# Mamba block, two routed mixture-of-experts passes and gated squared-ReLU attention

A Trainium2 kernel in Tile, and a series of changes to it. Each change is traced through the code, then its result is given.

Eight sequences are handled in four groups of two, and each round of the last loop interleaves up to three generator lanes: `mamba` for one group, an expert pass plus attention for the group before it, and a second expert pass plus the store for the group before that. An expert pass normalises its rows, picks two experts per row, scatters the rows into a DRAM buffer sorted into blocks of 128, sends each block through the weights of its expert and gathers the weighted results back into the residual. TensorE does projections and transposes into PSUM tiles, VectorE does scans and routing arithmetic, ScalarE does activations, and GpSimd issues the scatters and gathers. Dependences between engines follow from the recorded accesses to each tile in code order. Tags such as `mm`, `gu`, `dn` and `xn` are shared between lanes, so their slots are granted in the order in which the interleaved code first writes the tiles.

## The inputs

The reference program's inputs, by name, type and shape:

~~~text
L0_attn_a_x: float32 [8, 256, 128]
L0_attn_a_norm_scale: float32 [128]
L0_attn_a_in_w: float32 [128, 512]
L0_attn_a_in_b: float32 [512]
L0_attn_a_conv_w: float32 [4, 256]
L0_attn_a_conv_b: float32 [256]
L0_attn_a_xproj_w: float32 [256, 96]
L0_attn_a_dt_w: float32 [64, 256]
L0_attn_a_dt_b: float32 [256]
L0_attn_a_A_log: float32 [256, 16]
L0_attn_a_D: float32 [256]
L0_attn_a_out_w: float32 [256, 128]
L0_attn_a_out_b: float32 [128]
L0_attn_b_W_uv: float32 [128, 640]
L0_attn_b_b_uv: float32 [640]
L0_attn_b_gamma: float32 [2, 128]
L0_attn_b_beta: float32 [2, 128]
L0_attn_b_W_out: float32 [256, 128]
L0_attn_b_b_out: float32 [128]
L0_ffn_router_w: float32 [128, 8]
L0_ffn_w_gate: float32 [8, 128, 352]
L0_ffn_w_up: float32 [8, 128, 352]
L0_ffn_w_down: float32 [8, 352, 128]
~~~

## The kernel

This version passes the check below.

~~~python
from contextlib import ExitStack
import concourse.bass as bass
import concourse.tile as tile
from concourse import mybir
from concourse.masks import make_identity
from concourse._compat import with_exitstack
FP = mybir.dt.float32
AF = mybir.ActivationFunctionType
ALU = mybir.AluOpType
AX = mybir.AxisListType
PSUM = bass.MemoryType.PSUM
DRAM = bass.MemoryType.DRAM
@with_exitstack
def kernel_body(
    ctx: ExitStack,
    tc: tile.TileContext,
    x: bass.AP,
    norm_scale: bass.AP,
    in_w: bass.AP,
    in_b: bass.AP,
    conv_w: bass.AP,
    conv_b: bass.AP,
    xproj_w: bass.AP,
    dt_w: bass.AP,
    dt_b: bass.AP,
    A_log: bass.AP,
    D: bass.AP,
    out_w: bass.AP,
    out_b: bass.AP,
    W_uv: bass.AP,
    b_uv: bass.AP,
    gamma: bass.AP,
    beta: bass.AP,
    W_out: bass.AP,
    b_out: bass.AP,
    router_w: bass.AP,
    w_gate: bass.AP,
    w_up: bass.AP,
    w_down: bass.AP,
    out: bass.AP,
):
    nc = tc.nc
    P = 128
    B, T, H = x.shape
    I = out_w.shape[0]
    N = A_log.shape[1]
    R = dt_w.shape[0]
    K = conv_w.shape[0]
    E, _, F = w_gate.shape
    NI = I // P
    GB = 2
    G = GB * T
    NG = B // GB
    NT = G // P
    NC = 4
    XW = R + 2 * N
    FC = [(f, min(P, F - f)) for f in range(0, F, P)]
    NF = len(FC)
    EW = 2 * F + NF * H
    TOP = 2
    NB = (TOP * G - E) // P + E
    SE = W_out.shape[0]
    NE = SE // P
    LN_EPS = 1e-5
    RMS_EPS = 1e-6
    const = ctx.enter_context(tc.tile_pool(name="const", bufs=1))
    resid = ctx.enter_context(tc.tile_pool(name="resid", bufs=NG))
    norm = ctx.enter_context(tc.tile_pool(name="norm", bufs=4))
    mam = ctx.enter_context(tc.tile_pool(name="mam", bufs=1))
    scan = ctx.enter_context(tc.tile_pool(name="scan", bufs=2))
    ffn = ctx.enter_context(tc.tile_pool(name="ffn", bufs=2))
    small = ctx.enter_context(tc.tile_pool(name="small", bufs=3))
    att = ctx.enter_context(tc.tile_pool(name="att", bufs=1))
    dram = ctx.enter_context(tc.tile_pool(name="dram", bufs=2, space=DRAM))
    ps_mm = ctx.enter_context(tc.tile_pool(name="ps_mm", bufs=2, space=PSUM))
    ps_y = ctx.enter_context(tc.tile_pool(name="ps_y", bufs=1, space=PSUM))
    ps_gu = ctx.enter_context(tc.tile_pool(name="ps_gu", bufs=3, space=PSUM))
    ps_dn = ctx.enter_context(tc.tile_pool(name="ps_dn", bufs=1, space=PSUM))
    hbm = ctx.enter_context(tc.tile_pool(name="hbm", bufs=1, space=DRAM))
    def load_x(g):
        t = resid.tile([P, NT, H], FP, tag="x", name=f"x_{g}")
        nc.sync.dma_start(
            t, x[g * GB : (g + 1) * GB].rearrange("b (c p) h -> p (b c) h", p=P)
        )
        return t
    xs = [load_x(0)]
    rows = {}
    vecs = const.tile([32, P], FP, name="vecs")
    nc.vector.memset(vecs, 0.0)
    nrow = 0
    for name, src in (
        ("norm_scale", norm_scale.rearrange("(c p) -> c p", p=P)),
        ("in_b", in_b.rearrange("(c p) -> c p", p=P)),
        ("conv_w", conv_w.rearrange("k (c p) -> (k c) p", p=P)),
        ("conv_b", conv_b.rearrange("(c p) -> c p", p=P)),
        ("dt_b", dt_b.rearrange("(c p) -> c p", p=P)),
        ("D", D.rearrange("(c p) -> c p", p=P)),
        ("b_uv", b_uv.rearrange("(c p) -> c p", p=P)),
        ("gamma", gamma),
        ("beta", beta),
    ):
        n = src.shape[0]
        nc.scalar.dma_start(vecs[nrow : nrow + n, :], src)
        rows[name] = nrow
        nrow += n
    in_w_sb = const.tile([P, in_w.shape[1]], FP, name="in_w_sb")
    nc.sync.dma_start(in_w_sb, in_w)
    xproj_sb = const.tile([P, NI, XW], FP, name="xproj_sb")
    nc.scalar.dma_start(xproj_sb, xproj_w.rearrange("(c p) w -> p c w", p=P))
    dt_w_sb = const.tile([R, I], FP, name="dt_w_sb")
    nc.scalar.dma_start(dt_w_sb, dt_w)
    a_sb = const.tile([P, NI, N], FP, name="a_sb")
    nc.sync.dma_start(a_sb, A_log.rearrange("(c p) n -> p c n", p=P))
    out_w_sb = const.tile([P, NI, H], FP, name="out_w_sb")
    nc.sync.dma_start(out_w_sb, out_w.rearrange("(c p) h -> p c h", p=P))
    out_b_row = const.tile([1, H], FP, name="out_b_row")
    nc.sync.dma_start(out_b_row, out_b.rearrange("(o h) -> o h", o=1))
    xs += [load_x(g) for g in range(1, NG)]
    router_sb = const.tile([P, E], FP, name="router_sb")
    nc.gpsimd.dma_start(router_sb, router_w)
    we_sb = const.tile([P, E, EW], FP, name="we_sb")
    for h0 in range(0, E, E // 2):
        es = slice(h0, h0 + E // 2)
        nc.gpsimd.dma_start(we_sb[:, es, 0:F], w_gate[es].rearrange("e h f -> h e f"))
        nc.gpsimd.dma_start(we_sb[:, es, F : 2 * F], w_up[es].rearrange("e h f -> h e f"))
        for j, (f0, fn) in enumerate(FC):
            d0 = 2 * F + j * H
            nc.gpsimd.dma_start(
                we_sb[:fn, es, d0 : d0 + H],
                w_down[es, f0 : f0 + fn, :].rearrange("e f h -> f e h"),
            )
    we_flat = we_sb.rearrange("p e w -> p (e w)")
    wuv_sb = const.tile([P, W_uv.shape[1]], FP, name="wuv_sb")
    nc.gpsimd.dma_start(wuv_sb, W_uv)
    wout_sb = const.tile([P, NE, H], FP, name="wout_sb")
    nc.gpsimd.dma_start(wout_sb, W_out.rearrange("(c p) h -> p c h", p=P))
    b_v_row = const.tile([1, SE], FP, name="b_v_row")
    nc.gpsimd.dma_start(
        b_v_row, b_uv[SE : 2 * SE].rearrange("(o h) -> o h", o=1)
    )
    b_out_row = const.tile([1, H], FP, name="b_out_row")
    nc.gpsimd.dma_start(b_out_row, b_out.rearrange("(o h) -> o h", o=1))
    ident = const.tile([P, P], FP, name="ident")
    make_identity(nc, ident)
    ones_row = const.tile([1, P], FP, name="ones_row")
    nc.vector.memset(ones_row, 1.0)
    ln_eps = const.tile([P, 1], FP, name="ln_eps")
    nc.vector.memset(ln_eps, LN_EPS)
    rms_eps = const.tile([P, 1], FP, name="rms_eps")
    nc.vector.memset(rms_eps, RMS_EPS)
    zero = const.tile([P, 1], FP, name="zero")
    nc.vector.memset(zero, 0.0)
    rank = const.tile([P, NT, E], FP, name="rank")
    for e in range(E):
        nc.vector.memset(rank[:, :, e : e + 1], float(E - e))
    upper = const.tile([P, P], FP, name="upper")
    nc.gpsimd.memset(upper, 1.0)
    nc.gpsimd.affine_select(
        upper, upper, pattern=[[1, P]], compare_op=ALU.is_gt, fill=0.0,
        base=0, channel_multiplier=-1,
    )
    ones = const.tile([P, P], FP, name="ones")
    nc.vector.memset(ones, 1.0)
    again = const.tile([P, E, NT], FP, name="again")
    nc.vector.memset(again, 1.0)
    nc.vector.memset(again[:, :, 0:1], 0.0)
    full = const.tile([P, NT], FP, name="full")
    for k in range(NT):
        nc.vector.memset(full[:, k : k + 1], float(k * P))
    block_i = const.tile([1, NB], mybir.dt.int32, name="block_i")
    nc.gpsimd.iota(block_i, pattern=[[1, NB]], base=0, channel_multiplier=0)
    block_no = const.tile([1, NB], FP, name="block_no")
    nc.vector.tensor_copy(block_no, block_i)
    slots_in = [hbm.tile([NB * P, H], FP, name=f"slots_in{i}") for i in range(2)]
    slots_out = [hbm.tile([NB * P, H], FP, name=f"slots_out{i}") for i in range(2)]
    blank = const.tile([P, H], FP, name="blank")
    nc.gpsimd.memset(blank, 0.0)
    for d in slots_in:
        nc.sync.dma_start(
            d.rearrange("(b p) h -> p b h", p=P), blank.unsqueeze(1).to_broadcast([P, NB, H])
        )
    inner = [const.tile([P, NF * P], FP, name=f"inner{i}") for i in range(3)]
    turn = [0]
    for t in inner:
        nc.gpsimd.memset(t[:, F:], 0.0)
    cols_ps = ps_mm.tile([P, 512], FP, tag="mm", name="cols_ps")
    nc.tensor.transpose(cols_ps[:, :32], vecs, ident[:32, :32])
    cols = const.tile([P, 32], FP, name="cols")
    nc.vector.tensor_copy(cols, cols_ps[:, :32])
    def col(name, i=0):
        r = rows[name] + i
        return cols[:, r : r + 1]
    q_gb = const.tile([P, 2], FP, name="q_gb")
    nc.vector.tensor_scalar_mul(q_gb[:, 0:1], col("gamma", 0), 1.0 / T)
    nc.vector.tensor_scalar_mul(q_gb[:, 1:2], col("beta", 0), 1.0 / T)
    nc.scalar.activation(a_sb, a_sb, AF.Exp, bias=zero)
    nc.vector.tensor_scalar_mul(a_sb, a_sb, -1.0)
    def layernorm(xg, name):
        st = small.tile([P, NT, nc.vector.BN_STATS_DIM], FP, tag="st", name=f"st_{name}")
        mv = small.tile([P, NT, nc.vector.BN_AGGR_DIM], FP, tag="mv", name=f"mv_{name}")
        for t in range(NT):
            nc.vector.bn_stats(st[:, t, :], xg[:, t, :])
            nc.vector.bn_aggr(mv[:, t, :], st[:, t, :])
        rstd = small.tile([P, NT], FP, tag="rstd", name=f"rstd_{name}")
        nc.scalar.activation(rstd, mv[:, :, 1], AF.Sqrt, bias=ln_eps)
        nc.vector.reciprocal(rstd, rstd)
        xn = norm.tile([P, NT, H], FP, tag="xn", name=f"xn_{name}")
        for t in range(NT):
            nc.vector.tensor_scalar(
                xn[:, t, :], xg[:, t, :], mv[:, t, 0:1], rstd[:, t : t + 1],
                ALU.subtract, ALU.mult,
            )
        return xn
    def transposed(xn, name, scale=None):
        ps = ps_mm.tile([P, NT, P], FP, tag="mm", name=f"tp_{name}")
        for t in range(NT):
            nc.tensor.transpose(ps[:, t, :], xn[:, t, :], ident)
        xT = norm.tile([P, G], FP, tag="xT", name=f"xT_{name}", bufs=3)
        flat = ps.rearrange("p t q -> p (t q)")
        if scale is None:
            nc.scalar.copy(xT, flat)
        else:
            nc.scalar.mul(xT, flat, scale)
        return xT
    def project_back(xg, srcT, w_sb, bias_row, name):
        ps = ps_mm.tile([P, NT, H], FP, tag="mm", name=f"pb_{name}")
        for t in range(NT):
            nc.tensor.matmul(ps[:, t, :], lhsT=ones_row, rhs=bias_row, start=True, stop=False)
            for c in range(len(srcT)):
                nc.tensor.matmul(
                    ps[:, t, :], lhsT=srcT[c][:, t * P : (t + 1) * P], rhs=w_sb[:, c, :],
                    start=False, stop=(c == len(srcT) - 1),
                )
        nc.vector.tensor_add(xg, xg, ps)
    def mamba(g):
        xg = xs[g]
        xn = layernorm(xg, f"m{g}")
        ss = small.tile([P, NT], FP, tag="ss", name=f"ss_{g}")
        sq = mam.tile([P, H], FP, tag="rsq", name=f"rsq_{g}")
        for t in range(NT):
            nc.scalar.activation(
                sq, xn[:, t, :], AF.Square, accum_out=ss[:, t : t + 1]
            )
        rr = small.tile([P, NT], FP, tag="rr", name=f"rr_{g}")
        nc.scalar.activation(rr, ss, AF.Sqrt, bias=rms_eps, scale=1.0 / H)
        nc.vector.reciprocal(rr, rr)
        for t in range(NT):
            nc.vector.tensor_scalar_mul(xn[:, t, :], xn[:, t, :], rr[:, t : t + 1])
        xT = transposed(xn, f"m{g}", scale=col("norm_scale"))
        yield
        h = []
        for c in range(NI):
            ps = ps_mm.tile([P, G], FP, tag="mm", name=f"hid_{g}_{c}")
            nc.tensor.matmul(ps, lhsT=in_w_sb[:, c * P : (c + 1) * P], rhs=xT, start=True, stop=True)
            hp = mam.tile([P, GB, K - 1 + T], FP, tag="hp", name=f"hp_{g}_{c}")
            nc.gpsimd.memset(hp[:, :, 0 : K - 1], 0.0)
            nc.scalar.activation(
                hp[:, :, K - 1 :], ps.rearrange("p (b t) -> p b t", b=GB),
                AF.Identity, bias=col("in_b", c),
            )
            cv = mam.tile([P, GB, T], FP, tag="cv", name=f"cv_{g}_{c}")
            nc.vector.tensor_scalar_mul(cv, hp[:, :, 0:T], col("conv_w", c))
            for k in range(1, K):
                nc.vector.scalar_tensor_tensor(
                    cv, hp[:, :, k : k + T], col("conv_w", k * NI + c), cv,
                    ALU.mult, ALU.add,
                )
            hc = mam.tile([P, G], FP, tag=f"h{c}", name=f"h_{g}_{c}")
            nc.scalar.activation(
                hc, cv.rearrange("p b t -> p (b t)"), AF.Silu, bias=col("conv_b", c)
            )
            h.append(hc)
            yield
        gate = []
        for c in range(NI):
            ps = ps_mm.tile([P, G], FP, tag="mm", name=f"gat_{g}_{c}")
            w0 = I + c * P
            nc.tensor.matmul(ps, lhsT=in_w_sb[:, w0 : w0 + P], rhs=xT, start=True, stop=True)
            gc = mam.tile([P, G], FP, tag=f"g{c}", name=f"g_{g}_{c}")
            nc.scalar.activation(gc, ps, AF.Silu, bias=col("in_b", NI + c))
            gate.append(gc)
        ps = ps_mm.tile([P, G], FP, tag="mm", name=f"xpj_{g}")
        for c in range(NI):
            nc.tensor.matmul(ps[:XW, :], lhsT=xproj_sb[:, c, :], rhs=h[c], start=(c == 0), stop=(c == NI - 1))
        xpj = mam.tile([XW, G], FP, tag="xpj", name=f"xpj_sb_{g}")
        nc.vector.tensor_copy(xpj, ps[:XW, :])
        bc = dram.tile([2 * N, G], FP, tag="bc", name=f"bc_{g}")
        nc.sync.dma_start(bc, xpj[R:XW, :])
        yield
        delta, du = [], []
        for c in range(NI):
            ps = ps_mm.tile([P, G], FP, tag="mm", name=f"dt_{g}_{c}")
            nc.tensor.matmul(ps, lhsT=dt_w_sb[:, c * P : (c + 1) * P], rhs=xpj[:R, :], start=True, stop=True)
            dl = mam.tile([P, G], FP, tag=f"dl{c}", name=f"dl_{g}_{c}")
            ex = mam.tile([P, G], FP, tag="ex", name=f"ex_{g}_{c}")
            ww = mam.tile([P, G], FP, tag="ww", name=f"ww_{g}_{c}")
            nc.scalar.activation(ex, ps, AF.Abs, bias=col("dt_b", c))
            nc.vector.tensor_scalar(dl, ps, col("dt_b", c), 0.0, ALU.add, ALU.max)
            nc.scalar.activation(ex, ex, AF.Exp, bias=zero, scale=-1.0)
            nc.vector.tensor_scalar_add(ww, ex, 1.0)
            nc.vector.scalar_tensor_tensor(ex, ww, 1.0, ex, ALU.subtract, ALU.subtract)
            nc.scalar.activation(ww, ww, AF.Ln, bias=zero)
            nc.vector.tensor_sub(ww, ww, ex)
            nc.vector.tensor_add(dl, dl, ww)
            dc = mam.tile([P, G], FP, tag=f"du{c}", name=f"du_{g}_{c}")
            nc.vector.tensor_mul(dc, dl, h[c])
            delta.append(dl)
            du.append(dc)
            yield
        ys = [ps_y.tile([P, G], FP, tag=f"y{c}", name=f"y_{g}_{c}") for c in range(NI)]
        for q in range(N // NC):
            bt = scan.tile([P, NC, G], FP, tag="bt", name=f"bt_{g}_{q}")
            ct = scan.tile([P, NC, G], FP, tag="ct", name=f"ct_{g}_{q}")
            n0 = q * NC
            nc.sync.dma_start(bt, bc[n0 : n0 + NC, :].partition_broadcast(P))
            nc.sync.dma_start(ct, bc[N + n0 : N + n0 + NC, :].partition_broadcast(P))
            for c in range(NI):
                da = scan.tile([P, NC, G], FP, tag="da", name=f"da_{g}_{q}_{c}")
                for n in range(NC):
                    nc.scalar.activation(
                        da[:, n, :], delta[c], AF.Exp, bias=zero,
                        scale=a_sb[:, c, n0 + n : n0 + n + 1],
                    )
                st = scan.tile([P, NC, G], FP, tag="st", name=f"st_{g}_{q}_{c}")
                nc.vector.tensor_mul(
                    st, bt, du[c].unsqueeze(1).to_broadcast([P, NC, G])
                )
                for n in range(NC):
                    for b in range(GB):
                        s = slice(b * T, (b + 1) * T)
                        nc.vector.tensor_tensor_scan(
                            st[:, n, s], da[:, n, s], st[:, n, s], 0.0, ALU.mult, ALU.add
                        )
                nc.vector.tensor_mul(st, st, ct)
                for n in range(NC):
                    nc.tensor.matmul(
                        ys[c], lhsT=ident, rhs=st[:, n, :],
                        start=(n0 + n == 0), stop=(n0 + n == N - 1),
                    )
                yield
        for c in range(NI):
            nc.vector.scalar_tensor_tensor(du[c], h[c], col("D", c), ys[c], ALU.mult, ALU.add)
            nc.vector.tensor_mul(du[c], du[c], gate[c])
        project_back(xg, du, out_w_sb, out_b_row, f"m{g}")
        yield
    STEPS_MOE = 5 + NB // 4
    STEPS_SSM = 2 + NI + 1 + NI + NI * N // NC
    STOP = object()
    def moe(g, which):
        nm = f"{which}{g}"
        xg = xs[g]
        xn = layernorm(xg, nm)
        xT = transposed(xn, nm)
        lg = ps_mm.tile([P, NT, E], FP, tag="mm", name=f"lg_{nm}")
        for t in range(NT):
            nc.tensor.matmul(
                lg[:, t, :], lhsT=xT[:, t * P : (t + 1) * P], rhs=router_sb,
                start=True, stop=True,
            )
        def stile(tag, wide=True):
            shape = [P, NT, E] if wide else [P, NT]
            return small.tile(shape, FP, tag=tag, name=f"{tag}_{nm}")
        def wide(t):
            return t.unsqueeze(2).to_broadcast([P, NT, E])
        pr = stile("pr")
        mx = stile("mx", False)
        nc.vector.tensor_reduce(mx, lg, AX.X, ALU.max)
        nc.vector.tensor_tensor(pr, lg, wide(mx), ALU.subtract)
        nc.scalar.activation(pr, pr, AF.Exp, bias=zero)
        nc.vector.tensor_reduce(mx, pr, AX.X, ALU.add)
        nc.vector.reciprocal(mx, mx)
        nc.vector.tensor_mul(pr, pr, wide(mx))
        def pick(p, oh, tag):
            top = stile(f"top{tag}", False)
            first = stile("first", False)
            nc.vector.tensor_reduce(top, p, AX.X, ALU.max)
            nc.vector.tensor_tensor(oh, p, wide(top), ALU.is_equal)
            nc.vector.tensor_mul(oh, oh, rank)
            nc.vector.tensor_reduce(first, oh, AX.X, ALU.max)
            nc.vector.tensor_tensor(oh, oh, wide(first), ALU.is_equal)
            return top
        oh = small.tile([P, TOP, NT, E], FP, tag="oh", name=f"oh_{nm}")
        top1 = pick(pr, oh[:, 0], "1")
        nc.vector.scalar_tensor_tensor(pr, oh[:, 0], -4.0, pr, ALU.mult, ALU.add)
        top2 = pick(pr, oh[:, 1], "2")
        nc.vector.tensor_add(mx, top1, top2)
        nc.vector.reciprocal(mx, mx)
        nc.vector.tensor_mul(top1, top1, mx)
        nc.vector.tensor_mul(top2, top2, mx)
        yield
        mask = small.tile([P, E, NT], FP, tag="mask", name=f"mask_{nm}")
        nc.vector.tensor_add(mask.rearrange("p e t -> p t e"), oh[:, 0], oh[:, 1])
        runs = small.tile([P, E, NT], FP, tag="runs", name=f"runs_{nm}")
        flat = "p e t -> p (e t)"
        nc.vector.tensor_tensor_scan(
            runs.rearrange(flat), again.rearrange(flat), mask.rearrange(flat), 0.0, ALU.mult, ALU.add
        )
        earlier = small.tile([P, E, NT], FP, tag="earlier", name=f"earlier_{nm}")
        nc.vector.tensor_sub(earlier, runs, mask)
        pos = ps_mm.tile([P, E * NT + E], FP, tag="mm", name=f"pos_{nm}")
        nc.tensor.matmul(pos[:, 0 : E * NT], lhsT=upper, rhs=mask.rearrange(flat), start=True, stop=False)
        nc.tensor.matmul(pos[:, 0 : E * NT], lhsT=ones, rhs=earlier.rearrange(flat), start=False, stop=True)
        nc.tensor.matmul(pos[:, E * NT :], lhsT=ones, rhs=runs[:, :, NT - 1], start=True, stop=True)
        more = small.tile([P, E, NT], FP, tag="more", name=f"more_{nm}")
        nc.vector.tensor_tensor(
            more, pos[:, E * NT :].unsqueeze(2).to_broadcast([P, E, NT]),
            full.unsqueeze(1).to_broadcast([P, E, NT]), ALU.is_gt,
        )
        nblk = small.tile([P, E], FP, tag="nblk", name=f"nblk_{nm}")
        nc.vector.tensor_reduce(nblk, more, AX.X, ALU.add)
        ends = small.tile([P, E], FP, tag="ends", name=f"ends_{nm}")
        nc.vector.tensor_tensor_scan(ends, ones[:, 0:E], nblk, 0.0, ALU.mult, ALU.add)
        nc.vector.tensor_sub(nblk, ends, nblk)
        place = small.tile([P, E, NT], FP, tag="place", name=f"place_{nm}")
        nc.vector.scalar_tensor_tensor(
            place, nblk.unsqueeze(2).to_broadcast([P, E, NT]), float(P),
            pos[:, 0 : E * NT].rearrange("p (e t) -> p e t", e=E), ALU.mult, ALU.add,
        )
        for k in range(TOP):
            nc.vector.tensor_mul(oh[:, k], oh[:, k], place.rearrange("p e t -> p t e"))
        slot = small.tile([P, TOP, NT], mybir.dt.int32, tag="slot", name=f"slot_{nm}")
        slot_f = small.tile([P, TOP, NT], FP, tag="slot_f", name=f"slot_f_{nm}")
        nc.vector.tensor_reduce(slot_f, oh, AX.X, ALU.add)
        nc.vector.tensor_copy(slot, slot_f)
        past = small.tile([1, NB, E], FP, tag="past", name=f"past_{nm}")
        nc.vector.tensor_tensor(
            past, block_no.unsqueeze(2).to_broadcast([1, NB, E]),
            ends[0:1, :].unsqueeze(1).to_broadcast([1, NB, E]), ALU.is_ge,
        )
        owner = small.tile([1, NB], FP, tag="owner", name=f"owner_{nm}")
        nc.vector.tensor_reduce(owner, past, AX.X, ALU.add)
        where = small.tile([1, NB], mybir.dt.int32, tag="where", name=f"where_{nm}")
        nc.vector.tensor_scalar(where, owner, float(E - 1), float(EW), ALU.min, ALU.mult)
        di, do = slots_in["pr".index(which)], slots_out["pr".index(which)]
        sent = []
        for t in range(NT):
            for k in range(TOP):
                i = nc.gpsimd.indirect_dma_start(
                    out=di, out_offset=bass.IndirectOffsetOnAxis(ap=slot[:, k, t : t + 1], axis=0),
                    in_=xn[:, t, :], in_offset=None,
                )
                for s in sent:
                    tc.declare_no_dep(i.ins, s, reason="slots differ")
                sent.append(i.ins)
        yield
        BT = 4
        def gated(b, xT):
            at = nc.tensor.value_load(where[0:1, b : b + 1], min_val=0, max_val=(E - 1) * EW)
            gp = ps_gu.tile([P, F], FP, tag="gu", name=f"gp_{nm}_{b}")
            nc.tensor.matmul(gp, lhsT=xT, rhs=we_flat[:, bass.ds(at, F)], start=True, stop=True)
            sg = ffn.tile([P, F], FP, tag="sg", name=f"sg_{nm}_{b}")
            nc.scalar.activation(sg, gp, AF.Silu, bias=zero)
            up = ps_gu.tile([P, F], FP, tag="gu", name=f"up_{nm}_{b}")
            nc.tensor.matmul(up, lhsT=xT, rhs=we_flat[:, bass.ds(at + F, F)], start=True, stop=True)
            it = inner[turn[0] % len(inner)]
            turn[0] += 1
            nc.vector.tensor_mul(it[:, 0:F], up, sg)
            return b, at, it
        def down(ps, b, at, it):
            tp = ps_gu.tile([P, NF, P], FP, tag="gu", name=f"itp_{nm}_{b}")
            for j in range(NF):
                nc.tensor.transpose(tp[:, j, :], it[:, j * P : (j + 1) * P], ident)
            itT = ffn.tile([P, NF, P], FP, tag="itT", name=f"itT_{nm}_{b}")
            nc.scalar.copy(itT, tp)
            for j, (f0, fn) in enumerate(FC):
                nc.tensor.matmul(
                    ps[:, b % BT, :], lhsT=itT[:fn, j, :],
                    rhs=we_flat[:fn, bass.ds(at + 2 * F + j * H, H)],
                    start=(j == 0), stop=(j == NF - 1),
                )
        for b0 in range(0, NB, BT):
            n = min(BT, NB - b0)
            rows_of = slice(b0 * P, (b0 + n) * P)
            xb = ffn.tile([P, BT, H], FP, tag="xb", name=f"xb_{nm}_{b0}")
            nc.sync.dma_start(xb[:, 0:n, :], di[rows_of, :].rearrange("(b p) h -> p b h", p=P))
            ps = ps_mm.tile([P, BT, P], FP, tag="mm", name=f"xbp_{nm}_{b0}")
            for i in range(n):
                nc.tensor.transpose(ps[:, i, :], xb[:, i, :], ident)
            xbT = ffn.tile([P, BT, P], FP, tag="xbT", name=f"xbT_{nm}_{b0}")
            nc.scalar.copy(xbT[:, 0:n, :], ps[:, 0:n, :])
            ps = ps_dn.tile([P, BT, H], FP, tag="dn", name=f"dn_{nm}_{b0}")
            before = None
            for i in range(n):
                now = gated(b0 + i, xbT[:, i, :])
                if before is not None:
                    down(ps, *before)
                before = now
            down(ps, *before)
            yb = ffn.tile([P, BT, H], FP, tag="yb", name=f"yb_{nm}_{b0}")
            nc.vector.tensor_copy(yb[:, 0:n, :], ps[:, 0:n, :])
            nc.sync.dma_start(do[rows_of, :].rearrange("(b p) h -> p b h", p=P), yb[:, 0:n, :])
            yield
        for t in range(NT):
            for k, top in enumerate((top1, top2)):
                yk = ffn.tile([P, H], FP, tag=f"yk{k}", name=f"yk_{nm}_{t}_{k}")
                nc.gpsimd.indirect_dma_start(
                    out=yk, out_offset=None, in_=do,
                    in_offset=bass.IndirectOffsetOnAxis(ap=slot[:, k, t : t + 1], axis=0),
                )
                nc.vector.scalar_tensor_tensor(
                    xg[:, t, :], yk, top[:, t : t + 1], xg[:, t, :], ALU.mult, ALU.add
                )
        yield
    def attention(g):
        xg = xs[g]
        xT = transposed(layernorm(xg, f"a{g}"), f"a{g}")
        uT = []
        for c in range(NE):
            ps = ps_gu.tile([P, G], FP, tag="gu", name=f"u_{g}_{c}")
            nc.tensor.matmul(ps, lhsT=wuv_sb[:, c * P : (c + 1) * P], rhs=xT, start=True, stop=True)
            u = att.tile([P, G], FP, tag=f"u{c}", name=f"uT_{g}_{c}")
            nc.scalar.activation(u, ps, AF.Silu, bias=col("b_uv", c))
            uT.append(u)
        ps = ps_gu.tile([P, G], FP, tag="gu", name=f"base_{g}")
        nc.tensor.matmul(ps, lhsT=wuv_sb[:, 2 * SE : 2 * SE + P], rhs=xT, start=True, stop=True)
        base = att.tile([P, G], FP, tag="base", name=f"baseT_{g}")
        nc.scalar.activation(base, ps, AF.Silu, bias=col("b_uv", 2 * NE))
        qT = att.tile([P, G], FP, tag="q", name=f"qT_{g}")
        nc.vector.tensor_scalar(qT, base, q_gb[:, 0:1], q_gb[:, 1:2], ALU.mult, ALU.add)
        kT = att.tile([P, G], FP, tag="k", name=f"kT_{g}")
        nc.vector.tensor_scalar(kT, base, col("gamma", 1), col("beta", 1), ALU.mult, ALU.add)
        v = att.tile([P, NT, SE], FP, tag="v", name=f"v_{g}")
        for t0 in range(0, NT, 2):
            ps = ps_gu.tile([P, 2, SE], FP, tag="gu", name=f"v_{g}_{t0}")
            for i in range(2):
                t = t0 + i
                nc.tensor.matmul(ps[:, i, :], lhsT=ones_row, rhs=b_v_row, start=True, stop=False)
                nc.tensor.matmul(
                    ps[:, i, :], lhsT=xT[:, t * P : (t + 1) * P], rhs=wuv_sb[:, SE : 2 * SE],
                    start=False, stop=True,
                )
            nc.scalar.activation(v[:, t0 : t0 + 2, :], ps, AF.Silu, bias=zero)
        yield
        MC = T // P
        for b in range(GB):
            s = slice(b * T, (b + 1) * T)
            ps = ps_gu.tile([P, MC, T], FP, tag="gu", name=f"sc_{g}_{b}")
            for m in range(MC):
                k0 = b * T + m * P
                nc.tensor.matmul(ps[:, m, :], lhsT=kT[:, k0 : k0 + P], rhs=qT[:, s], start=True, stop=True)
            sq = att.tile([P, MC, T], FP, tag="sq", name=f"sq_{g}_{b}")
            nc.scalar.activation(sq, ps, AF.Relu, bias=zero)
            nc.vector.tensor_mul(sq, sq, sq)
            ps = ps_gu.tile([P, NE, T], FP, tag="gu", name=f"av_{g}_{b}")
            for c in range(NE):
                for m in range(MC):
                    nc.tensor.matmul(
                        ps[:, c, :], lhsT=v[:, b * MC + m, c * P : (c + 1) * P], rhs=sq[:, m, :],
                        start=(m == 0), stop=(m == MC - 1),
                    )
            for c in range(NE):
                nc.vector.tensor_mul(uT[c][:, s], uT[c][:, s], ps[:, c, :])
            yield
        project_back(xg, uT, wout_sb, b_out_row, f"a{g}")
        yield
    def first(g):
        yield from moe(g, "p")
        yield from attention(g)
    def second(g):
        yield from moe(g, "r")
        nc.sync.dma_start(
            out[g * GB : (g + 1) * GB].rearrange("b (c p) h -> p (b c) h", p=P), xs[g]
        )
        yield
    for r in range(NG + 2):
        lanes = []
        if r >= 2:
            lanes.append([second(r - 2), STEPS_MOE + 1])
        if 1 <= r <= NG:
            lanes.append([first(r - 1), STEPS_MOE + 2 + GB])
        if r < NG:
            lanes.append([mamba(r), STEPS_SSM])
        done = [0] * len(lanes)
        while any(l[0] for l in lanes):
            i = min((d / l[1], i) for i, (l, d) in enumerate(zip(lanes, done)) if l[0])[1]
            done[i] += 1
            if next(lanes[i][0], STOP) is STOP:
                lanes[i][0] = None
_INS = [
    'L0_attn_a_x', 'L0_attn_a_norm_scale', 'L0_attn_a_in_w', 'L0_attn_a_in_b',
    'L0_attn_a_conv_w', 'L0_attn_a_conv_b', 'L0_attn_a_xproj_w', 'L0_attn_a_dt_w',
    'L0_attn_a_dt_b', 'L0_attn_a_A_log', 'L0_attn_a_D', 'L0_attn_a_out_w',
    'L0_attn_a_out_b', 'L0_attn_b_W_uv', 'L0_attn_b_b_uv', 'L0_attn_b_gamma',
    'L0_attn_b_beta', 'L0_attn_b_W_out', 'L0_attn_b_b_out', 'L0_ffn_router_w',
    'L0_ffn_w_gate', 'L0_ffn_w_up', 'L0_ffn_w_down',
]
_OUTS = [((8, 256, 128), 'float32')]
def kernel(**inputs):
    import numpy as _np
    import concourse.bacc as _bacc
    import concourse.tile as _tile
    from concourse import mybir as _mybir
    from concourse.bass_utils import run_bass_kernel_spmd as _run
    nc = _bacc.Bacc("TRN2", target_bir_lowering=False, num_devices=1)
    arrays, args = {}, []
    for name in _INS:
        a = _np.ascontiguousarray(inputs[name])
        arrays[f"in_{name}_dram"] = a
        args.append(nc.dram_tensor(f"in_{name}_dram", a.shape, _mybir.dt.from_np(a.dtype), kind="ExternalInput").ap())
    for i, (shape, dtype) in enumerate(_OUTS):
        dt = _mybir.dt.from_np(_np.dtype(dtype))
        args.append(nc.dram_tensor(f"out_{i}_dram", shape, dt, kind="ExternalOutput").ap())
    with _tile.TileContext(nc) as tc:
        kernel_body(tc, *args)
    r = _run(nc, [arrays], core_ids=[0])
    got = tuple(r.results[0][f"out_{i}_dram"] for i in range(len(_OUTS)))
    return got[0]
~~~

## The check

Each version is built for the chip and then run in the instruction-level simulator with its race detector on. The run must end, and the outputs must be finite and agree with the reference within bounds. A version can fail by a data race (a PSUM bank conflict among them), a semaphore race, a deadlock, NaN or inf, wrong values, a read of memory that it has not written, or a refusal by the build. The simulator fills memory that was never written with NaN and refuses most reads of bytes that still belong to an earlier tile. Tile gives a tile its slot at its first write; tiles of one tag take their slots in the order in which the code first writes them, while other ready work may be reordered; a deadlock over slots is found when the kernel is built.

## Change 1, to the kernel above

~~~diff
--- before.py
+++ after.py
@@ -65,7 +65,7 @@
     RMS_EPS = 1e-6
     const = ctx.enter_context(tc.tile_pool(name="const", bufs=1))
     resid = ctx.enter_context(tc.tile_pool(name="resid", bufs=NG))
-    norm = ctx.enter_context(tc.tile_pool(name="norm", bufs=4))
+    norm = ctx.enter_context(tc.tile_pool(name="norm", bufs=2))
     mam = ctx.enter_context(tc.tile_pool(name="mam", bufs=1))
     scan = ctx.enter_context(tc.tile_pool(name="scan", bufs=2))
     ffn = ctx.enter_context(tc.tile_pool(name="ffn", bufs=2))
@@ -215,7 +215,7 @@
         ps = ps_mm.tile([P, NT, P], FP, tag="mm", name=f"tp_{name}")
         for t in range(NT):
             nc.tensor.transpose(ps[:, t, :], xn[:, t, :], ident)
-        xT = norm.tile([P, G], FP, tag="xT", name=f"xT_{name}", bufs=3)
+        xT = norm.tile([P, G], FP, tag="xT", name=f"xT_{name}")
         flat = ps.rearrange("p t q -> p (t q)")
         if scale is None:
             nc.scalar.copy(xT, flat)
@@ -343,7 +343,8 @@
             nc.vector.tensor_mul(du[c], du[c], gate[c])
         project_back(xg, du, out_w_sb, out_b_row, f"m{g}")
         yield
-    STEPS_MOE = 5 + NB // 4
+    turn = [0]
+    STEPS_MOE = 6 + NB // 2
     STEPS_SSM = 2 + NI + 1 + NI + NI * N // NC
     STOP = object()
     def moe(g, which):
@@ -431,7 +432,8 @@
         nc.vector.tensor_reduce(owner, past, AX.X, ALU.add)
         where = small.tile([1, NB], mybir.dt.int32, tag="where", name=f"where_{nm}")
         nc.vector.tensor_scalar(where, owner, float(E - 1), float(EW), ALU.min, ALU.mult)
-        di, do = slots_in["pr".index(which)], slots_out["pr".index(which)]
+        di, do = slots_in[turn[0] % 2], slots_out[turn[0] % 2]
+        turn[0] += 1
         sent = []
         for t in range(NT):
             for k in range(TOP):
@@ -443,53 +445,63 @@
                     tc.declare_no_dep(i.ins, s, reason="slots differ")
                 sent.append(i.ins)
         yield
+        xb = ffn.tile([P, NB, H], FP, tag="xb", name=f"xb_{nm}", bufs=1)
+        nc.sync.dma_start(xb, di.rearrange("(b p) h -> p b h", p=P))
         BT = 4
-        def gated(b, xT):
-            at = nc.tensor.value_load(where[0:1, b : b + 1], min_val=0, max_val=(E - 1) * EW)
-            gp = ps_gu.tile([P, F], FP, tag="gu", name=f"gp_{nm}_{b}")
-            nc.tensor.matmul(gp, lhsT=xT, rhs=we_flat[:, bass.ds(at, F)], start=True, stop=True)
-            sg = ffn.tile([P, F], FP, tag="sg", name=f"sg_{nm}_{b}")
-            nc.scalar.activation(sg, gp, AF.Silu, bias=zero)
-            up = ps_gu.tile([P, F], FP, tag="gu", name=f"up_{nm}_{b}")
-            nc.tensor.matmul(up, lhsT=xT, rhs=we_flat[:, bass.ds(at + F, F)], start=True, stop=True)
-            it = inner[turn[0] % len(inner)]
-            turn[0] += 1
-            nc.vector.tensor_mul(it[:, 0:F], up, sg)
-            return b, at, it
-        def down(ps, b, at, it):
+        xbT = {}
+        def turn_blocks(b0):
+            n = min(BT, NB - b0)
+            ps = ps_mm.tile([P, BT, P], FP, tag="mm", name=f"xbp_{nm}_{b0}")
+            for i in range(n):
+                nc.tensor.transpose(ps[:, i, :], xb[:, b0 + i, :], ident)
+            t = ffn.tile([P, BT, P], FP, tag="xbT", name=f"xbT_{nm}_{b0}")
+            nc.scalar.copy(t[:, 0:n, :], ps[:, 0:n, :])
+            for i in range(n):
+                xbT[b0 + i] = t[:, i, :]
+        dn = {}
+        def down(b, at, it):
             tp = ps_gu.tile([P, NF, P], FP, tag="gu", name=f"itp_{nm}_{b}")
             for j in range(NF):
                 nc.tensor.transpose(tp[:, j, :], it[:, j * P : (j + 1) * P], ident)
             itT = ffn.tile([P, NF, P], FP, tag="itT", name=f"itT_{nm}_{b}")
             nc.scalar.copy(itT, tp)
+            if b % BT == 0:
+                dn[b // BT] = ps_dn.tile([P, BT, H], FP, tag="dn", name=f"dn_{nm}_{b}")
+            ps = dn[b // BT]
             for j, (f0, fn) in enumerate(FC):
                 nc.tensor.matmul(
                     ps[:, b % BT, :], lhsT=itT[:fn, j, :],
                     rhs=we_flat[:fn, bass.ds(at + 2 * F + j * H, H)],
                     start=(j == 0), stop=(j == NF - 1),
                 )
-        for b0 in range(0, NB, BT):
-            n = min(BT, NB - b0)
-            rows_of = slice(b0 * P, (b0 + n) * P)
-            xb = ffn.tile([P, BT, H], FP, tag="xb", name=f"xb_{nm}_{b0}")
-            nc.sync.dma_start(xb[:, 0:n, :], di[rows_of, :].rearrange("(b p) h -> p b h", p=P))
-            ps = ps_mm.tile([P, BT, P], FP, tag="mm", name=f"xbp_{nm}_{b0}")
-            for i in range(n):
-                nc.tensor.transpose(ps[:, i, :], xb[:, i, :], ident)
-            xbT = ffn.tile([P, BT, P], FP, tag="xbT", name=f"xbT_{nm}_{b0}")
-            nc.scalar.copy(xbT[:, 0:n, :], ps[:, 0:n, :])
-            ps = ps_dn.tile([P, BT, H], FP, tag="dn", name=f"dn_{nm}_{b0}")
-            before = None
-            for i in range(n):
-                now = gated(b0 + i, xbT[:, i, :])
-                if before is not None:
-                    down(ps, *before)
-                before = now
-            down(ps, *before)
-            yb = ffn.tile([P, BT, H], FP, tag="yb", name=f"yb_{nm}_{b0}")
-            nc.vector.tensor_copy(yb[:, 0:n, :], ps[:, 0:n, :])
-            nc.sync.dma_start(do[rows_of, :].rearrange("(b p) h -> p b h", p=P), yb[:, 0:n, :])
-            yield
+            if b % BT == BT - 1 or b == NB - 1:
+                b0, n = b - b % BT, b % BT + 1
+                yb = ffn.tile([P, BT, H], FP, tag="yb", name=f"yb_{nm}_{b}")
+                nc.vector.tensor_copy(yb[:, 0:n, :], ps[:, 0:n, :])
+                nc.sync.dma_start(
+                    do[b0 * P : (b + 1) * P, :].rearrange("(b p) h -> p b h", p=P),
+                    yb[:, 0:n, :],
+                )
+        before = None
+        for b in range(NB):
+            if b % BT == 0:
+                turn_blocks(b)
+            at = nc.tensor.value_load(where[0:1, b : b + 1], min_val=0, max_val=(E - 1) * EW)
+            gp = ps_gu.tile([P, F], FP, tag="gu", name=f"gp_{nm}_{b}")
+            nc.tensor.matmul(gp, lhsT=xbT[b], rhs=we_flat[:, bass.ds(at, F)], start=True, stop=True)
+            sg = ffn.tile([P, F], FP, tag="sg", name=f"sg_{nm}_{b}")
+            nc.scalar.activation(sg, gp, AF.Silu, bias=zero)
+            up = ps_gu.tile([P, F], FP, tag="gu", name=f"up_{nm}_{b}")
+            nc.tensor.matmul(up, lhsT=xbT[b], rhs=we_flat[:, bass.ds(at + F, F)], start=True, stop=True)
+            it = inner[b % len(inner)]
+            nc.vector.tensor_mul(it[:, 0:F], up, sg)
+            if before is not None:
+                down(*before)
+            before = (b, at, it)
+            if b % 2:
+                yield
+        down(*before)
+        yield
         for t in range(NT):
             for k, top in enumerate((top1, top2)):
                 yk = ffn.tile([P, H], FP, tag=f"yk{k}", name=f"yk_{nm}_{t}_{k}")
~~~

The change gives `norm`'s `xn` and `xT` two slots each, loads all blocks of a `moe` call into one single-slot `xb`, yields every two blocks, and picks the slot buffers by `turn`. Two things are to be checked: whether every `xn` can get its slot while three lanes interleave, and whether the one `xb` slot can be released while both `moe` lanes share `mm` in code order.

The loop takes the lane with the smallest `d / l[1]`, so in round 2 `second(0)`, `first(1)` and `mamba(2)` each run step one before any runs step two. The `xn` tiles are first written in the order `xn_r0`, `xn_p1`, `xn_m2`, with two slots. The last readers of the first two are the scatters of step two, `in_=xn[:, t, :]`, whose offsets `slot` are computed from `pos`, a `mm` tile.

`tp_m2` is a `mm` tile too and precedes both `pos` tiles in code. It needs `xn_m2`, which needs a slot of `xn_r0` or `xn_p1`, which need a `pos`, which must follow `tp_m2`. The circle closes. `hp_2_0`, already memset, waits for `hid_2_0` out of `xT_m2`, so `hp_2_1` waits on the single `hp` slot.

The `xb` place is a second circle. `xb_r0` waits for `xb_p1`, whose last transposes write a `mm` tile behind `xbp_r0_0`, and `xbp_r0_0` reads `xb_r0`. Both loads follow the blocked scatters, so the `xn` circle is met first.

Verdict: it deadlocks.

Result: the version deadlocked.

~~~text
DeadlockException: Deadlock detected!
Tile hp_2_1_1811 (needed by I-1812, InstMemset from kernel.py::256) is waiting for a slot of tag 'hp' of pool 'mam' (bufs=1); all of that tag's slots are held by hp_2_0_1693.
Tile xn_m2_1611 (needed by I-1612, InstTensorScalarPtr from kernel.py::209) is waiting for a slot of tag 'xn' of pool 'norm' (bufs=2); all of that tag's slots are held by xn_p1_1553, xn_r0_1495.
If the tiles on a line above must be live at the same time, raise bufs= for their tag or give some of them another tag.
  line 615, in kernel: with _tile.TileContext(nc) as tc:
~~~

## Change 2, to the kernel above

~~~diff
--- before.py
+++ after.py
@@ -65,7 +65,7 @@
     RMS_EPS = 1e-6
     const = ctx.enter_context(tc.tile_pool(name="const", bufs=1))
     resid = ctx.enter_context(tc.tile_pool(name="resid", bufs=NG))
-    norm = ctx.enter_context(tc.tile_pool(name="norm", bufs=4))
+    norm = ctx.enter_context(tc.tile_pool(name="norm", bufs=2))
     mam = ctx.enter_context(tc.tile_pool(name="mam", bufs=1))
     scan = ctx.enter_context(tc.tile_pool(name="scan", bufs=2))
     ffn = ctx.enter_context(tc.tile_pool(name="ffn", bufs=2))
@@ -74,7 +74,7 @@
     dram = ctx.enter_context(tc.tile_pool(name="dram", bufs=2, space=DRAM))
     ps_mm = ctx.enter_context(tc.tile_pool(name="ps_mm", bufs=2, space=PSUM))
     ps_y = ctx.enter_context(tc.tile_pool(name="ps_y", bufs=1, space=PSUM))
-    ps_gu = ctx.enter_context(tc.tile_pool(name="ps_gu", bufs=3, space=PSUM))
+    ps_gu = ctx.enter_context(tc.tile_pool(name="ps_gu", bufs=4, space=PSUM))
     ps_dn = ctx.enter_context(tc.tile_pool(name="ps_dn", bufs=1, space=PSUM))
     hbm = ctx.enter_context(tc.tile_pool(name="hbm", bufs=1, space=DRAM))
     def load_x(g):
@@ -144,10 +144,8 @@
     make_identity(nc, ident)
     ones_row = const.tile([1, P], FP, name="ones_row")
     nc.vector.memset(ones_row, 1.0)
-    ln_eps = const.tile([P, 1], FP, name="ln_eps")
-    nc.vector.memset(ln_eps, LN_EPS)
-    rms_eps = const.tile([P, 1], FP, name="rms_eps")
-    nc.vector.memset(rms_eps, RMS_EPS)
+    half = const.tile([P, NT], FP, name="half")
+    nc.vector.memset(half, -0.5)
     zero = const.tile([P, 1], FP, name="zero")
     nc.vector.memset(zero, 0.0)
     rank = const.tile([P, NT, E], FP, name="rank")
@@ -183,6 +181,9 @@
     turn = [0]
     for t in inner:
         nc.gpsimd.memset(t[:, F:], 0.0)
+    decay = [const.tile([P, NC, GB, T], FP, name=f"decay{i}") for i in range(2)]
+    for t in decay:
+        nc.vector.memset(t[:, :, :, 0:1], 0.0)
     cols_ps = ps_mm.tile([P, 512], FP, tag="mm", name="cols_ps")
     nc.tensor.transpose(cols_ps[:, :32], vecs, ident[:32, :32])
     cols = const.tile([P, 32], FP, name="cols")
@@ -202,8 +203,8 @@
             nc.vector.bn_stats(st[:, t, :], xg[:, t, :])
             nc.vector.bn_aggr(mv[:, t, :], st[:, t, :])
         rstd = small.tile([P, NT], FP, tag="rstd", name=f"rstd_{name}")
-        nc.scalar.activation(rstd, mv[:, :, 1], AF.Sqrt, bias=ln_eps)
-        nc.vector.reciprocal(rstd, rstd)
+        nc.gpsimd.tensor_scalar(rstd, mv[:, :, 1], LN_EPS, None, ALU.add)
+        nc.gpsimd.tensor_tensor(rstd, rstd, half, ALU.pow)
         xn = norm.tile([P, NT, H], FP, tag="xn", name=f"xn_{name}")
         for t in range(NT):
             nc.vector.tensor_scalar(
@@ -242,8 +243,8 @@
                 sq, xn[:, t, :], AF.Square, accum_out=ss[:, t : t + 1]
             )
         rr = small.tile([P, NT], FP, tag="rr", name=f"rr_{g}")
-        nc.scalar.activation(rr, ss, AF.Sqrt, bias=rms_eps, scale=1.0 / H)
-        nc.vector.reciprocal(rr, rr)
+        nc.gpsimd.tensor_scalar(rr, ss, 1.0 / H, RMS_EPS, ALU.mult, ALU.add)
+        nc.gpsimd.tensor_tensor(rr, rr, half, ALU.pow)
         for t in range(NT):
             nc.vector.tensor_scalar_mul(xn[:, t, :], xn[:, t, :], rr[:, t : t + 1])
         xT = transposed(xn, f"m{g}", scale=col("norm_scale"))
@@ -307,39 +308,37 @@
             delta.append(dl)
             du.append(dc)
             yield
-        ys = [ps_y.tile([P, G], FP, tag=f"y{c}", name=f"y_{g}_{c}") for c in range(NI)]
-        for q in range(N // NC):
-            bt = scan.tile([P, NC, G], FP, tag="bt", name=f"bt_{g}_{q}")
-            ct = scan.tile([P, NC, G], FP, tag="ct", name=f"ct_{g}_{q}")
-            n0 = q * NC
-            nc.sync.dma_start(bt, bc[n0 : n0 + NC, :].partition_broadcast(P))
-            nc.sync.dma_start(ct, bc[N + n0 : N + n0 + NC, :].partition_broadcast(P))
-            for c in range(NI):
-                da = scan.tile([P, NC, G], FP, tag="da", name=f"da_{g}_{q}_{c}")
+        for c in range(NI):
+            y = ps_y.tile([P, G], FP, tag="y", name=f"y_{g}_{c}")
+            for q in range(N // NC):
+                bt = scan.tile([P, NC, G], FP, tag="bt", name=f"bt_{g}_{c}_{q}")
+                ct = scan.tile([P, NC, G], FP, tag="ct", name=f"ct_{g}_{c}_{q}")
+                n0 = q * NC
+                nc.sync.dma_start(bt, bc[n0 : n0 + NC, :].partition_broadcast(P))
+                nc.sync.dma_start(ct, bc[N + n0 : N + n0 + NC, :].partition_broadcast(P))
+                da = decay[q % 2]
+                dl = delta[c].rearrange("p (b t) -> p b t", b=GB)
                 for n in range(NC):
                     nc.scalar.activation(
-                        da[:, n, :], delta[c], AF.Exp, bias=zero,
+                        da[:, n, :, 1:], dl[:, :, 1:], AF.Exp, bias=zero,
                         scale=a_sb[:, c, n0 + n : n0 + n + 1],
                     )
-                st = scan.tile([P, NC, G], FP, tag="st", name=f"st_{g}_{q}_{c}")
+                st = scan.tile([P, NC, G], FP, tag="st", name=f"st_{g}_{c}_{q}")
                 nc.vector.tensor_mul(
                     st, bt, du[c].unsqueeze(1).to_broadcast([P, NC, G])
                 )
-                for n in range(NC):
-                    for b in range(GB):
-                        s = slice(b * T, (b + 1) * T)
-                        nc.vector.tensor_tensor_scan(
-                            st[:, n, s], da[:, n, s], st[:, n, s], 0.0, ALU.mult, ALU.add
-                        )
+                flat = st.rearrange("p n g -> p (n g)")
+                nc.vector.tensor_tensor_scan(
+                    flat, da.rearrange("p n b t -> p (n b t)"), flat, 0.0, ALU.mult, ALU.add
+                )
                 nc.vector.tensor_mul(st, st, ct)
                 for n in range(NC):
                     nc.tensor.matmul(
-                        ys[c], lhsT=ident, rhs=st[:, n, :],
+                        y, lhsT=ident, rhs=st[:, n, :],
                         start=(n0 + n == 0), stop=(n0 + n == N - 1),
                     )
                 yield
-        for c in range(NI):
-            nc.vector.scalar_tensor_tensor(du[c], h[c], col("D", c), ys[c], ALU.mult, ALU.add)
+            nc.vector.scalar_tensor_tensor(du[c], h[c], col("D", c), y, ALU.mult, ALU.add)
             nc.vector.tensor_mul(du[c], du[c], gate[c])
         project_back(xg, du, out_w_sb, out_b_row, f"m{g}")
         yield
~~~

The change cuts `xn` to two slots, moves both inverse square roots to `nc.gpsimd`, and merges the scans over preset `decay` buffers with one `y` tag and four `gu` slots. Two things are to be checked: whether every interleaved lane's `xn` gets a slot without waiting on later `mm` tiles, and whether `decay`'s zero columns restart the merged scan at each state and sequence.

In round 2 all three lanes start with `d` equal to 0, so the code runs step one of `second(0)`, `first(1)` and `mamba(2)` in that order. `layernorm` first writes `xn_r0`, `xn_p1` and then `xn_m2`, and `bufs=2` gives two slots. `xn_r0` and `xn_p1` stay live until the `indirect_dma_start` calls of step two, which take their offsets from `slot` and so from the `mm` tile `pos`. `transposed` for `mamba(2)` writes `tp_m2`, also `mm`, ahead of both `pos` tiles in code.

So `xn_m2` waits for a scatter, the scatter for its `pos`, `pos` for the first write of `tp_m2`, and `tp_m2` for `xn_m2`. `hp_2_0` has its memset but cannot finish without `xT_m2`, and `hp_2_1` waits for that one slot. Moving the roots to `nc.gpsimd` alters none of these waits.

`decay` is sound: column 0 of each of the `NC * GB` = 8 runs is 0 and activations write only `1:`, so each run restarts from its own first input. The build ends in a deadlock over `xn`.

Verdict: it deadlocks.

Result: the version deadlocked.

~~~text
DeadlockException: Deadlock detected!
Tile hp_2_1_1672 (needed by I-1673, InstMemset from kernel.py::257) is waiting for a slot of tag 'hp' of pool 'mam' (bufs=1); all of that tag's slots are held by hp_2_0_1550.
Tile xn_m2_1523 (needed by I-1524, InstTensorScalarPtr from kernel.py::210) is waiting for a slot of tag 'xn' of pool 'norm' (bufs=2); all of that tag's slots are held by xn_p1_1465, xn_r0_1407.
If the tiles on a line above must be live at the same time, raise bufs= for their tag or give some of them another tag.
  line 602, in kernel: with _tile.TileContext(nc) as tc:
~~~

## Change 3, to the kernel above

~~~diff
--- before.py
+++ after.py
@@ -431,7 +431,8 @@
         nc.vector.tensor_reduce(owner, past, AX.X, ALU.add)
         where = small.tile([1, NB], mybir.dt.int32, tag="where", name=f"where_{nm}")
         nc.vector.tensor_scalar(where, owner, float(E - 1), float(EW), ALU.min, ALU.mult)
-        di, do = slots_in["pr".index(which)], slots_out["pr".index(which)]
+        di, do = slots_in[turn[0] % 2], slots_out[turn[0] % 2]
+        turn[0] += 1
         sent = []
         for t in range(NT):
             for k in range(TOP):
~~~

The change picks each `moe` call's `slots_in` and `slots_out` by the parity of `turn`, which `gated` also advances, instead of by `which`. Two things are to be checked: whether two `moe` calls in flight together always draw opposite parities of `turn[0]`, and whether the extra increments leave every `inner` buffer unwritten between its `tensor_mul` in `gated` and its transposes in `down`.

`turn[0]` is read for the buffers in step two of `moe` and otherwise moves only in `gated`, from step three on. Where two `moe` lanes share a round, their lengths are `STEPS_MOE + 1` and `STEPS_MOE + 2 + GB`. After step one the longer lane, `first`, takes step two; its fraction 2/(`STEPS_MOE` + 4) then exceeds 1/(`STEPS_MOE` + 1), so `second` takes step two before any `gated` of that round. `mamba` never touches `turn`. The draws are k and k + 1, opposite parities. Rounds follow each other in code, and `slots_in` and `slots_out` are tracked tiles, so a later round's scatter waits for earlier loads. That wait points backwards, and no tile whose slot is granted again lives across rounds, so it closes no circle.

For `inner`, the code between `gated` of a block and its `down` holds at most one other `gated`. No draw and no `yield` lies between, so its index is the next of three and differs. `down(ps, *before)` empties the pipeline before each `yield`. A draw only skips a buffer with no pending reader in code order, and reuse waits for the earlier transposes.

Verdict: it passes the check.

Result: the version passed the check.

## Change 4, on top of change 3

~~~diff
--- before.py
+++ after.py
@@ -65,7 +65,7 @@
     RMS_EPS = 1e-6
     const = ctx.enter_context(tc.tile_pool(name="const", bufs=1))
     resid = ctx.enter_context(tc.tile_pool(name="resid", bufs=NG))
-    norm = ctx.enter_context(tc.tile_pool(name="norm", bufs=4))
+    norm = ctx.enter_context(tc.tile_pool(name="norm", bufs=2))
     mam = ctx.enter_context(tc.tile_pool(name="mam", bufs=1))
     scan = ctx.enter_context(tc.tile_pool(name="scan", bufs=2))
     ffn = ctx.enter_context(tc.tile_pool(name="ffn", bufs=2))
@@ -180,7 +180,6 @@
             d.rearrange("(b p) h -> p b h", p=P), blank.unsqueeze(1).to_broadcast([P, NB, H])
         )
     inner = [const.tile([P, NF * P], FP, name=f"inner{i}") for i in range(3)]
-    turn = [0]
     for t in inner:
         nc.gpsimd.memset(t[:, F:], 0.0)
     cols_ps = ps_mm.tile([P, 512], FP, tag="mm", name="cols_ps")
@@ -215,7 +214,7 @@
         ps = ps_mm.tile([P, NT, P], FP, tag="mm", name=f"tp_{name}")
         for t in range(NT):
             nc.tensor.transpose(ps[:, t, :], xn[:, t, :], ident)
-        xT = norm.tile([P, G], FP, tag="xT", name=f"xT_{name}", bufs=3)
+        xT = norm.tile([P, G], FP, tag="xT", name=f"xT_{name}")
         flat = ps.rearrange("p t q -> p (t q)")
         if scale is None:
             nc.scalar.copy(xT, flat)
@@ -343,7 +342,8 @@
             nc.vector.tensor_mul(du[c], du[c], gate[c])
         project_back(xg, du, out_w_sb, out_b_row, f"m{g}")
         yield
-    STEPS_MOE = 5 + NB // 4
+    turn = [0]
+    STEPS_MOE = 6 + NB // 2
     STEPS_SSM = 2 + NI + 1 + NI + NI * N // NC
     STOP = object()
     def moe(g, which):
@@ -444,53 +444,63 @@
                     tc.declare_no_dep(i.ins, s, reason="slots differ")
                 sent.append(i.ins)
         yield
+        xb = ffn.tile([P, NB, H], FP, tag="xb", name=f"xb_{nm}", bufs=1)
+        nc.sync.dma_start(xb, di.rearrange("(b p) h -> p b h", p=P))
         BT = 4
-        def gated(b, xT):
-            at = nc.tensor.value_load(where[0:1, b : b + 1], min_val=0, max_val=(E - 1) * EW)
-            gp = ps_gu.tile([P, F], FP, tag="gu", name=f"gp_{nm}_{b}")
-            nc.tensor.matmul(gp, lhsT=xT, rhs=we_flat[:, bass.ds(at, F)], start=True, stop=True)
-            sg = ffn.tile([P, F], FP, tag="sg", name=f"sg_{nm}_{b}")
-            nc.scalar.activation(sg, gp, AF.Silu, bias=zero)
-            up = ps_gu.tile([P, F], FP, tag="gu", name=f"up_{nm}_{b}")
-            nc.tensor.matmul(up, lhsT=xT, rhs=we_flat[:, bass.ds(at + F, F)], start=True, stop=True)
-            it = inner[turn[0] % len(inner)]
-            turn[0] += 1
-            nc.vector.tensor_mul(it[:, 0:F], up, sg)
-            return b, at, it
-        def down(ps, b, at, it):
+        xbT = {}
+        def turn_blocks(b0):
+            n = min(BT, NB - b0)
+            ps = ps_mm.tile([P, BT, P], FP, tag="mm", name=f"xbp_{nm}_{b0}")
+            for i in range(n):
+                nc.tensor.transpose(ps[:, i, :], xb[:, b0 + i, :], ident)
+            t = ffn.tile([P, BT, P], FP, tag="xbT", name=f"xbT_{nm}_{b0}")
+            nc.scalar.copy(t[:, 0:n, :], ps[:, 0:n, :])
+            for i in range(n):
+                xbT[b0 + i] = t[:, i, :]
+        dn = {}
+        def down(b, at, it):
             tp = ps_gu.tile([P, NF, P], FP, tag="gu", name=f"itp_{nm}_{b}")
             for j in range(NF):
                 nc.tensor.transpose(tp[:, j, :], it[:, j * P : (j + 1) * P], ident)
             itT = ffn.tile([P, NF, P], FP, tag="itT", name=f"itT_{nm}_{b}")
             nc.scalar.copy(itT, tp)
+            if b % BT == 0:
+                dn[b // BT] = ps_dn.tile([P, BT, H], FP, tag="dn", name=f"dn_{nm}_{b}")
+            ps = dn[b // BT]
             for j, (f0, fn) in enumerate(FC):
                 nc.tensor.matmul(
                     ps[:, b % BT, :], lhsT=itT[:fn, j, :],
                     rhs=we_flat[:fn, bass.ds(at + 2 * F + j * H, H)],
                     start=(j == 0), stop=(j == NF - 1),
                 )
-        for b0 in range(0, NB, BT):
-            n = min(BT, NB - b0)
-            rows_of = slice(b0 * P, (b0 + n) * P)
-            xb = ffn.tile([P, BT, H], FP, tag="xb", name=f"xb_{nm}_{b0}")
-            nc.sync.dma_start(xb[:, 0:n, :], di[rows_of, :].rearrange("(b p) h -> p b h", p=P))
-            ps = ps_mm.tile([P, BT, P], FP, tag="mm", name=f"xbp_{nm}_{b0}")
-            for i in range(n):
-                nc.tensor.transpose(ps[:, i, :], xb[:, i, :], ident)
-            xbT = ffn.tile([P, BT, P], FP, tag="xbT", name=f"xbT_{nm}_{b0}")
-            nc.scalar.copy(xbT[:, 0:n, :], ps[:, 0:n, :])
-            ps = ps_dn.tile([P, BT, H], FP, tag="dn", name=f"dn_{nm}_{b0}")
-            before = None
-            for i in range(n):
-                now = gated(b0 + i, xbT[:, i, :])
-                if before is not None:
-                    down(ps, *before)
-                before = now
-            down(ps, *before)
-            yb = ffn.tile([P, BT, H], FP, tag="yb", name=f"yb_{nm}_{b0}")
-            nc.vector.tensor_copy(yb[:, 0:n, :], ps[:, 0:n, :])
-            nc.sync.dma_start(do[rows_of, :].rearrange("(b p) h -> p b h", p=P), yb[:, 0:n, :])
-            yield
+            if b % BT == BT - 1 or b == NB - 1:
+                b0, n = b - b % BT, b % BT + 1
+                yb = ffn.tile([P, BT, H], FP, tag="yb", name=f"yb_{nm}_{b}")
+                nc.vector.tensor_copy(yb[:, 0:n, :], ps[:, 0:n, :])
+                nc.sync.dma_start(
+                    do[b0 * P : (b + 1) * P, :].rearrange("(b p) h -> p b h", p=P),
+                    yb[:, 0:n, :],
+                )
+        before = None
+        for b in range(NB):
+            if b % BT == 0:
+                turn_blocks(b)
+            at = nc.tensor.value_load(where[0:1, b : b + 1], min_val=0, max_val=(E - 1) * EW)
+            gp = ps_gu.tile([P, F], FP, tag="gu", name=f"gp_{nm}_{b}")
+            nc.tensor.matmul(gp, lhsT=xbT[b], rhs=we_flat[:, bass.ds(at, F)], start=True, stop=True)
+            sg = ffn.tile([P, F], FP, tag="sg", name=f"sg_{nm}_{b}")
+            nc.scalar.activation(sg, gp, AF.Silu, bias=zero)
+            up = ps_gu.tile([P, F], FP, tag="gu", name=f"up_{nm}_{b}")
+            nc.tensor.matmul(up, lhsT=xbT[b], rhs=we_flat[:, bass.ds(at + F, F)], start=True, stop=True)
+            it = inner[b % len(inner)]
+            nc.vector.tensor_mul(it[:, 0:F], up, sg)
+            if before is not None:
+                down(*before)
+            before = (b, at, it)
+            if b % 2:
+                yield
+        down(*before)
+        yield
         for t in range(NT):
             for k, top in enumerate((top1, top2)):
                 yk = ffn.tile([P, H], FP, tag=f"yk{k}", name=f"yk_{nm}_{t}_{k}")
~~~

The change cuts `xn` and `xT` to two slots, loads a `moe` call's blocks into one single-slot `xb`, carries the block pipeline across yields, and leaves `turn` to count calls only. Two things are to be checked: whether `xn`'s two slots suffice for three lanes' first steps, and whether the `xb` of one `moe` lane can be released before the other lane's blocks need theirs.

`norm` now has `bufs=2`, and round 2 holds three lanes. Every lane at 0 is chosen before one at 1, so the code runs the first steps of `second(0)`, `first(1)` and `mamba(2)`, writing `xn_r0`, `xn_p1`, `xn_m2`. The first two fill both slots until their scatters in step two have read `xn[:, t, :]`. Those scatters need `slot`, hence `pos_r0` or `pos_p1`, both of tag `mm`.

`tp_m2` has tag `mm` and comes before both in code, so each `pos` waits for its first write. That write waits for `xn_m2`, and `xn_m2` waits for a scatter to free a slot: a closed circle. `hp_2_0` is held from its memset while `hid_2_0` lacks `xT_m2`, so `hp_2_1` stands behind the only `hp` slot.

The lone `xb` slot is a second fault. Step three of `first` loads `xb_p1` before step three of `second` asks for `xb_r0`; `xbp_r0_0` then needs `xb_r0`, while the last `mm` tile reading `xb_p1` must follow `xbp_r0_0`. It is met later, since the scatters feeding these loads never start.

Verdict: it deadlocks.

Result: the version deadlocked.

~~~text
DeadlockException: Deadlock detected!
Tile hp_2_1_1811 (needed by I-1812, InstMemset from kernel.py::255) is waiting for a slot of tag 'hp' of pool 'mam' (bufs=1); all of that tag's slots are held by hp_2_0_1693.
Tile xn_m2_1611 (needed by I-1612, InstTensorScalarPtr from kernel.py::208) is waiting for a slot of tag 'xn' of pool 'norm' (bufs=2); all of that tag's slots are held by xn_p1_1553, xn_r0_1495.
If the tiles on a line above must be live at the same time, raise bufs= for their tag or give some of them another tag.
  line 614, in kernel: with _tile.TileContext(nc) as tc:
~~~
